# A change to a kernel

A Trainium2 kernel in raw Bass. Each change is traced through the code before it is run; then its result is given, and at the end why.

## The inputs

From the reference program:

~~~python
kernel_name = 'mk_gnn_preln_d2_gnn_r64_76b543'
~~~

The reference program's inputs, by name, type and shape:

~~~text
x: float32 [50000, 256]
src: int32 [12500]
dst: int32 [12500]
edge_attr_16: float32 [12500, 16]
edge_attr_4: float32 [12500, 4]
L0_gnn_W: float32 [256, 256]
L0_gnn_b: float32 [256]
L1_gnn_W_up0: float32 [64, 64]
L1_gnn_W_up1: float32 [64, 64]
L1_gnn_M1: float32 [16, 64]
L1_gnn_M2: float32 [64, 64]
L1_gnn_M3: float32 [64, 64]
L1_gnn_M4: float32 [64, 256]
L1_gnn_W_lin0: float32 [64, 64]
L1_gnn_W_lin1: float32 [64, 64]
L1_gnn_Wsc0: float32 [64, 64]
L1_gnn_Wsc1: float32 [64, 64]
L1_gnn_Wc0: float32 [64, 5]
L1_gnn_Wc1: float32 [64, 4]
L1_gnn_WB0: float32 [64, 64]
L1_gnn_WB1: float32 [64, 64]
L1_gnn_gamma0: float32 [64]
L1_gnn_beta0: float32 [64]
L1_gnn_gamma1: float32 [64]
~~~

## The kernel

This version passes the check below. Parts that the changes do not touch are left out, as marked.

~~~python
from contextlib import ExitStack
import concourse.bass as bass
from concourse import mybir
ALU = mybir.AluOpType
ACT = mybir.ActivationFunctionType
F32 = mybir.dt.float32
BF16 = mybir.dt.bfloat16
F16 = mybir.dt.float16
I32 = mybir.dt.int32
P = 128
N = 50000
E = 12500
D = 256
C = 64
R = 16
J = 4
NG = P * J
G = -(-N // NG)
TAIL = N - (G - 1) * NG
TAILP = TAIL // J
T = -(-E // P)
T += T % 2
S = T // 2
# ... lines 24 to 30 stand in the diff
NOWHERE = 1 << 20
assert TAIL == TAILP * J and 0 < LASTP < T
class Step:
    def __init__(self, b, u, k, n, unroll, looped=False):
        self.b, self.u, self.k, self.n, self.unroll, self.looped = b, u, k, n, unroll, looped
    def at(self, d=0):
        return self.b * self.unroll + (self.u - d)
    def live(self, d=0):
        assert not self.looped or self.k >= d, "more steps have to come before the loop"
        return 0 <= self.k - d < self.n
    def slot(self, d, m):
        return (self.u - d) % m
    def uses(self, d, m):
        return self.b * (self.unroll // m) + (self.u - d) // m + 1
def run(eng, n, skew, body, first=2, unroll=4):
    hi = n // unroll - (1 if n % unroll == 0 else 0)
    for s in range(first * unroll):
        body(Step(s // unroll, s % unroll, s, n, unroll))
    with eng.Fori(first, hi, 1) as b:
        for u in range(unroll):
# ... lines 51 to 59 stand in the diff
    def __init__(self, sem, base=0):
        self.sem, self.base = sem, base
def done(eng, sem, s, d=0, per=1):
    if s.live(d):
        eng.wait_ge(sem.sem, s.at(d) * per + (per + sem.base))
def landed(eng, slots, s, d=0, dmas=1):
    if s.live(d):
        one = slots[s.slot(d, len(slots))]
        eng.wait_ge(one.sem, s.uses(d, len(slots)) * (16 * dmas) + one.base)
def all_landed(eng, slots, n, dmas=1):
    for i, one in enumerate(slots):
        eng.wait_ge(one.sem, 16 * dmas * len(range(i, n, len(slots))) + one.base)
def reused(slots, n, count):
    return [Signal(one.sem, one.base + 16 * len(range(i, n, len(slots)))) for i, one in enumerate(slots)][:count]
class Chain:
    def __init__(self, eng, sem, per=0, i=0, marked=0):
        self.eng, self.sem, self.base, self.per, self.k = eng, sem.sem, i * per + sem.base, per, marked
    def mark(self, instruction):
        self.k += 1
        instruction.then_inc(self.sem, 1)
    def wait(self):
        self.eng.wait_ge(self.sem, self.base + self.k)
    def __call__(self, instruction):
        self.mark(instruction)
        self.wait()
    def end(self):
        assert self.k == self.per, self.k
def build(nc, x, src, dst, ea16, ea4, W, b, Wup0, Wup1, M1, M2, M3, M4, Wlin0, Wlin1, Wsc0, Wsc1,
          Wc0, Wc1, WB0, WB1, gamma0, beta0, gamma1, out):
    with ExitStack() as ctx:
        def sb(name, shape, dt=F32):
            return ctx.enter_context(nc.sbuf_tensor(name, shape, dt))
        def sem(name):
            return ctx.enter_context(nc.semaphore(name))
        def sems(name, n):
            return [Signal(sem(f"{name}{i}")) for i in range(n)]
        def named(prefix, names):
            return {n: Signal(sem(f"{prefix}_{n}")) for n in names.split()}
        def after(signals, names):
            return {n: Signal(signals[n].sem, signals[n].base + S) for n in names.split()}
# ... lines 100 to 108 stand in the diff
        ident = sb("ident", [P, P])
        later = sb("later", [P, 2, 2 * P])
        ones = sb("ones", [P, P])
# ... lines 112 to 127 stand in the diff
        b3 = sb("b3", [3, 2 * D], BF16)
        up_w = sb("up_w", [P, 2, P])
# ... lines 130 to 135 left out
        sc_twice = sb("sc_twice", [P, 2, C])
        cw = sb("cw", [P, 9 * C])
# ... lines 138 to 160 stand in the diff
        onehot = sb("onehot", [P, 2, 2, 2, P + G * J], BF16)
        rbf = sb("rbf", [P, 2, 2, C])
        mlp_t = sb("mlp_t", [P, 4, P])
        tpb = sb("tpb", [P, 2, 2, 4, C])
        big = sb("big", [P, XS, J * D])
# ... lines 166 to 173 left out
        xg, msg_in = (big[:, i:i + 2, :].rearrange("p b (h a d) -> p (b h) a d", h=2, a=2) for i in (4, 6))
# ... lines 175 to 179 left out
        sidx_f = sb("sidx_f", [P, 2])
        sidx = sb("sidx", [P, 4, 2], I32)
# ... lines 182 to 192 left out
        mt, bt = (hb[:, a, 0:2, :].rearrange("p j d -> p (j d)") for a in range(2))
        asb, asq = (x1b[:, :, i * 2 * D:(i + 1) * 2 * D].rearrange("p s (a k c) -> p s a k c", a=2, k=4)
                    for i in range(2))
        vv = sb("vv", [P, 2, C])
# ... lines 197 to 205 stand in the diff
        slot_sum = sb("slot_sum", [P, 5 * C])
        fin = sb("fin", [P, 8, C])
        scale = sb("scale", [P, 4, C])
        bias = sb("bias", [P, C])
        bank = [ctx.enter_context(nc.psum_tensor(f"bank{i}", [P, 512], F32)) for i in range(8)]
# ... lines 211 to 218 left out
        def by_component(rows):
            return rows.rearrange("p (c x) -> p x c", x=3)
        def groups(table):
# ... lines 222 to 228 stand in the diff
            return t[:, bass.ds(s.at(d) * 2, 2)]
# ... lines 230 to 240 stand in the diff
                      (to[P - 1:P, 0:LASTP * w], e[(P - 1) * T:E, :].rearrange("(p t) r -> p (t r)", p=1)),
                      (to[P - 1:P, LASTP * w:T * w], e[E - PAD:E, :].rearrange("(p t) r -> p (t r)", p=1))]
        loads += [(w_in[:, i, :], W[i * P:(i + 1) * P, :]) for i in range(2)]
        loads += [(b_in, b.partition_broadcast(3))]
        for to, w0, w1 in ((up_w, Wup0, Wup1), (lin_w, Wlin0, Wlin1), (sc_w, Wsc0, Wsc1), (wb_w, WB0, WB1)):
# ... lines 246 to 250 left out
        loads += [(cw[:, 0:5 * C], Wc0.rearrange("c k -> (c k)").partition_broadcast(P)),
                  (cw[:, 5 * C:9 * C], Wc1.rearrange("c k -> (c k)").partition_broadcast(P))]
# ... lines 253 to 279 stand in the diff
            if chain != "chain_c":
                e3[chain] = Signal(e1[chain].sem, 2 * S * per)
        n_consts = []
        waited = {nc.gpsimd.engine: sem("waited_pool"), nc.tensor.engine: sem("waited_pe"),
                  nc.vector.engine: sem("waited_dve")}
        def settle(eng):
            eng.sem_inc(waited[eng.engine], 1)
        block = ctx.enter_context(nc.Block())
        @block.gpsimd
        def _(pool):
            g = nc.gpsimd
            n = [0]
            def const(instruction, wait=False):
                n[0] += 1
                instruction.then_inc(pre["consts"].sem, 1)
                if wait:
                    pool.wait_ge(pre["consts"].sem, n[0])
            const(g.memset(ident[:], 0.0), wait=True)
            const(g.affine_select(out=ident[:], in_=ident[:], compare_op=ALU.not_equal, fill=1.0, base=0,
                                  pattern=[[-1, P]], channel_multiplier=1))
            const(g.memset(later[:, 0, :], 1.0))
            const(g.memset(later[:, 1, 0:P], 0.0))
            const(g.memset(later[:, 1, P:2 * P], 1.0), wait=True)
            for a in range(2):
                v = later[:, a, a * P:(a + 1) * P]
                const(g.affine_select(out=v, in_=v, compare_op=ALU.is_gt, fill=0.0, base=0, pattern=[[1, P]],
                                      channel_multiplier=-1))
            const(g.memset(valid[:], 1.0))
            const(g.memset(node_ok[:], 1.0), wait=True)
            const(g.affine_select(out=valid[:], in_=valid[:], compare_op=ALU.is_gt, fill=0.0, base=E,
                                  pattern=[[-1, T]], channel_multiplier=-T))
            v = node_ok[:].rearrange("p (g j) -> p g j", j=J)
            const(g.affine_select(out=v, in_=v, compare_op=ALU.is_gt, fill=0.0, base=N, pattern=[[-NG, G], [-1, J]],
# ... lines 313 to 320 stand in the diff
            n_consts.append(n[0])
            for t in (up_w, lin_w, sc_w, wb_w, zeros, addb):
# ... lines 323 to 327 left out
            def rbf_step(s):
                if s.live():
                    if s.k == 0:
                        pool.wait_ge(pre["consts"].sem, n_consts[1])
                        pool.wait_ge(pre["edges"].sem, EDGES_LOADED)
                    done(pool, cnt["turned0"], s, 2)
                    settle(pool)
                    g.tensor_copy(rbf[:, s.slot(0, 2), :, 0:R],
                                  ea16_sb[:, bass.ds(s.at() * (2 * R), 2 * R)].rearrange("p (a r) -> p a r", a=2)
# ... lines 337 to 375 stand in the diff
                    done(pool, sm["sidx"], s, d)
                    landed(pool, out_sems, s, d + 1, dmas=2)
                    for i in range(2):
                        pool.indirect_dma_start(table, rows_of(sidx[:, s.slot(d, 4), i:i + 1]),
                                                addb[:, s.slot(d, 4), i, :], None,
# ... lines 381 to 387 stand in the diff
            pool.wait_ge(p1["x1"].sem, 2 * (G - 4))
            run_written_out(S, 4, e1_step)
# ... lines 390 to 417 stand in the diff
                    all_landed(pool, y_out, G)
                for i in range(2):
                    t = 2 * s.k + i
# ... lines 421 to 427 stand in the diff
        def _(sp):
            for to, what in edge_loads:
                sp.dma_start(to, what).then_inc(pre["edges"].sem, 16)
            sp.wait_ge(pre["consts"].sem, n_consts[1])
            for to, what in loads:
# ... lines 433 to 450 stand in the diff
                    done(sp, p1["x1"], s, XS, per=2)
                    rows, n = group(x_groups, s)
                    sp.dma_start(big[0:n, s.slot(0, XS), 0:J * D], rows).then_inc(x_in[s.slot(0, XS)].sem, 16)
                if s.live(4):
# ... lines 455 to 460 stand in the diff
                if s.live():
                    done(sp, e2["message"], s, 2)
# ... lines 463 to 476 stand in the diff
                if s.live(4):
                    done(sp, e3["o"], s, 4)
# ... lines 479 to 481 left out
            def p2_step(s):
                if s.k == 0:
                    all_landed(sp, ex_out, S)
                if s.k == 4:
                    for name in ("relu", "m_turned"):
                        sp.wait_ge(e3[name].sem, e3[name].base + S)
                if s.live():
                    done(sp, p2["out"], s, XS, per=2)
                    rows, n = group(x1_groups, s)
                    sp.dma_start(big[0:n, s.slot(0, XS), :], rows).then_inc(y_in[s.slot(0, XS)].sem, 16)
                if s.live(4):
                    done(sp, p2["out"], s, 4, per=2)
                    rows, n = group(out_groups, s, 4)
                    sp.dma_start(rows, x1b[0:n, s.slot(4, 2), 0:J * D]).then_inc(y_out[s.slot(4, 2)].sem, 16)
            run_groups(sp, 4, p2_step)
            all_landed(sp, eo_out, S)
            def f_step(s):
                if s.live():
                    a = s.slot(0, 4)
                    done(sp, f["rows"], s, 4)
                    sp.dma_start(big[:, a, 0:2 * D], edge_o[s.at()]).then_inc(f_in[a].sem, 16)
                    sp.dma_start(big[:, a, 2 * D:4 * D], edge_x[s.at()]).then_inc(f_in[a].sem, 16)
# ... lines 504 to 506 left out
        def _(pe):
            mm = nc.tensor.matmul
            layers = ((cnt["turned0"], bank[2]), (cnt["layer1"], bank[3]), (cnt["layer2"], bank[6]),
                      (cnt["layer3"], bank[7]))
            def count_step(s):
                if s.k == 0:
                    pe.wait_ge(pre["consts"].sem, n_consts[0])
                    pe.wait_ge(pre["mlp"].sem, MLP_LOADED)
# ... lines 515 to 541 left out
            pe.wait_ge(pre["consts"].sem, n_consts[1])
            pe.wait_ge(pre["inputs"].sem, LOADED)
            pe.wait_ge(pre["b3"].sem, 1)
# ... lines 545 to 575 left out
                            pe.wait_ge(p1["x1"].sem, s.at(3) * 2 + q + 1)
# ... lines 577 to 605 left out
            def e1_step(s):
# ... lines 607 to 617 left out
                if s.live(2):
# ... lines 619 to 626 left out
                    last.then_inc(e1["xw"].sem, 1)
# ... lines 628 to 655 left out
                            last = add_product(gram1, i + c, w[:, c * C:(c + 1) * C], h[:, 1 + c * C:1 + (c + 1) * C])
                    last.then_inc(e2["gram"].sem, 1)
# ... lines 658 to 664 stand in the diff
                    done(pe, e3["relu"], s, 2)
                    done(pe, e3["ht"], s, 3)
# ... lines 667 to 675 stand in the diff
                if s.live(4):
                    done(pe, e3["b"], s, 4)
                    done(pe, e3["bt"], s, 5)
                    turn(bsb[:, s.slot(4, 2)].rearrange("p a k c -> p a (k c)"), bank[3], e3["b_turned"])
                if s.live(2):
# ... lines 681 to 686 left out
                    last.then_inc(e3["a_done"].sem, 1)
                if s.live(4):
# ... lines 689 to 697 left out
                    last.then_inc(e3["o_done"].sem, 1)
# ... lines 699 to 708 left out
            mm(bank[3][:, 0:5 * C], ones[0:1, :], row_sb[:], start=True, stop=True).then_inc(fs["sums"].sem, 1)
            pe.wait_ge(fs["weights"].sem, 1)
            def p2_step(s):
# ... lines 712 to 725 left out
        def _(act):
            s_act = nc.scalar.activation
            act.wait_ge(pre["consts"].sem, n_consts[0])
            for to, what in mlp_loads:
                act.dma_start(to, what).then_inc(pre["mlp"].sem, 16)
# ... lines 731 to 748 left out
            act.wait_ge(pre["consts"].sem, n_consts[1])
            act.wait_ge(pre["deg"].sem, 1)
            s_act(deg[:], deg[:], ACT.Sqrt).then_inc(pre["root"].sem, 1)
            act.wait_ge(pre["dinv"].sem, 1)
            act.dma_start(node_tab.rearrange("(g p j) a -> p g (j a)", p=P, j=J),
                          of_node[:].rearrange("p (g j) a -> p g (j a)", j=J)).then_inc(pre["dinv_out"].sem, 16)
            def root(sm, which, k, a, n, s, d=0):
# ... lines 756 to 800 left out
                               ).then_inc(sm["add"].sem, 1)
# ... lines 802 to 822 left out
                    last.then_inc(e1["relu"].sem, 1)
# ... lines 824 to 839 left out
                    last.then_inc(e2["relu"].sem, 1)
# ... lines 841 to 863 left out
            def e3_step(s):
# ... lines 865 to 870 left out
                if s.live(2):
                    done(act, e3["m_turned"], s, 2)
                    done(act, e3["a_done"], s, 3)
                    nc.scalar.copy(mt, bank[1][:]).then_inc(e3["mt"].sem, 1)
# ... lines 875 to 878 left out
                if s.live(4):
                    done(act, e3["b_turned"], s, 4)
                    done(act, e3["o_done"], s, 5)
                    nc.scalar.copy(bt, bank[3][:]).then_inc(e3["bt"].sem, 1)
# ... lines 883 to 890 left out
                if s.live(1):
# ... lines 892 to 896 left out
                    last.then_inc(e3["relu"].sem, 1)
# ... lines 898 to 900 left out
            for i in range(2):
                act.wait_ge(fs["var"].sem, i + 1)
                s_act(fin[:, 6 + i, :], fin[:, 4 + i, :], ACT.Sqrt, bias=eps_col[:]).then_inc(fs["root"].sem, 1)
            def p2_step(s):
# ... lines 905 to 918 left out
                if s.live(1):
                    for j in range(2, J):
                        last = relu_row(hb[:, a, j, :], xj(big, s.slot(1, XS), D)[:, j, :], rs[:, 0, a], j)
                    last.then_inc(p2["relu"].sem, 1)
            run_groups(act, 2, p2_step)
        @block.vector
        def _(dve):
            v = nc.vector
            link = Chain(dve, pre["dve_chain"])
            dve.wait_ge(pre["consts"].sem, n_consts[0])
            dve.wait_ge(pre["edges"].sem, EDGES_LOADED)
# ... lines 930 to 960 stand in the diff
                chain(v.tensor_copy(bf[:, 1, :], f[:, 1, :]))
                chain(v.tensor_tensor(f[:, 2, :], f[:, 1, :], bf[:, 1, :], ALU.subtract))
# ... lines 963 to 980 left out
            dve.wait_ge(pre["inputs"].sem, LOADED)
            dve.wait_ge(pre["consts"].sem, n_consts[1])
# ... lines 983 to 987 left out
            v.tensor_copy(b3[:, D:2 * D], b3[:, 0:D]).then_inc(pre["b3"].sem, 1)
# ... lines 989 to 993 left out
            link(v.tensor_copy(poly_vv[:, 0, :], c0[:, 2]))
            dve.wait_ge(cnt["counted"].sem, S)
# ... lines 996 to 1006 stand in the diff
            link(v.reciprocal(dinv, deg[:]))
            v.tensor_tensor(dinv2[:], dinv, dinv, ALU.mult).then_inc(pre["dinv"].sem, 1)
            dve.wait_ge(pre["dinv"].sem, 1)
# ... lines 1010 to 1027 left out
            def minus_mean(sm, one, a, n):
                one.wait()
                v.scalar_tensor_tensor(out=rs[:, 0, a, 1, 0:n], in0=mv[:, 0, a, 0:n, 0], scalar=-1.0,
                                       in1=rs[:, 0, a, 0, 0:n], op0=ALU.mult, op1=ALU.mult
                                       ).then_inc(sm["norm1" if sm is p1 else "norm"].sem, 1)
                one.end()
            def p1_step(s):
# ... lines 1035 to 1057 left out
                if s.live(2):
                    x1 = xj(x1b, s.slot(2, 2), D)
                    landed(dve, x1_out, s, 4)
                    done(dve, p1["relu2"], s, 4)
                if s.live(3):
                    one.wait()
                    v.scalar_tensor_tensor(out=rs[:, 1, a, 2, :], in0=mv[:, 1, a, :, 0], scalar=-1.0,
                                           in1=rs[:, 1, a, 1, :], op0=ALU.mult, op1=ALU.mult
                                           ).then_inc(p1["norm2"].sem, 1)
# ... lines 1067 to 1069 left out
                if s.live(2):
                    for q in range(2):
                        dve.wait_ge(p1["xw"].sem, s.at(2) * 2 + q + 1)
# ... lines 1073 to 1082 left out
                        last.then_inc(p1["x1"].sem, 1)
# ... lines 1084 to 1111 left out
            def find_last(one, s, d):
                one.wait()
                one.mark(v.scalar_tensor_tensor(out=pair(last_in_pair, s, d), in0=n_later[:], scalar=0.0,
                                                in1=pair(valid, s, d), op0=ALU.is_equal, op1=ALU.mult))
# ... lines 1116 to 1125 stand in the diff
                return moments(sm, "chain_a", 0, [xg[:, s.slot(0, 4), i, 0:D] for i in range(2)], s)
            def take_own(sm, s, index):
                done(dve, sm["others"], s, 2)
                if sm is e2:
                    done(dve, e2["differences"], s, 2)
                    v.tensor_scalar(own[:, s.slot(0, 2), 2:4], pair(index, s), -1.0, None, ALU.mult)
# ... lines 1132 to 1147 stand in the diff
                if s.live(1):
                    norm = one_over(e1, s.slot(1, 2), 2, s, 1)
# ... lines 1150 to 1156 left out
                if s.live(1):
                    last_ones = count_later(e1, s, 1)
                    done(dve, e1["v"], s, 5)
                    c = pair(node_edge, s, 1)
                    v.tensor_tensor(coef[:, s.slot(1, 4), :], c[:, :, 0, 0], c[:, :, 1, 0], ALU.mult
# ... lines 1162 to 1168 stand in the diff
                if s.live():
                    take_own(e2, s, dst_c)
# ... lines 1171 to 1186 left out
                if s.live(2):
                    last_ones = count_later(e2, s, 2)
# ... lines 1189 to 1196 left out
                if message:
                    for i in range(2):
                        v.scalar_tensor_tensor(out=m[:, i, 1:4, :], in0=up[:, i, 1:4, :], scalar=s0[i],
# ... lines 1200 to 1212 stand in the diff
                    for i in range(2):
                        last = v.scalar_tensor_tensor(out=m[:, i, 0, :], in0=up[:, i, 0, :], scalar=s0[i],
# ... lines 1215 to 1226 left out
            def e3_step(s):
                if s.live(1):
                    norm = one_over(e3, s.slot(1, 2), 2, s, 1)
                if s.live():
                    sums = edge_moments(e3, e3_got, s, 2)
                if s.live(1):
# ... lines 1233 to 1239 stand in the diff
                    a = s.slot(3, 2)
                    one = Chain(dve, e3["chain_p"], 6, s.at(3))
# ... lines 1242 to 1269 left out
            dve.wait_ge(e3["summed"].sem, S)
# ... lines 1271 to 1290 left out
            v.tensor_tensor(fin[:, 4, :], fin[:, 1, :], fin[:, 4, :], ALU.subtract).then_inc(fs["var"].sem, 2)
            dve.wait_ge(fs["root"].sem, 2)
# ... lines 1293 to 1300 left out
            v.tensor_tensor(bias[:], g_b[:, 1, :], bias[:], ALU.subtract).then_inc(fs["weights"].sem, 1)
            def p2_step(s):
# ... lines 1303 to 1306 left out
                o, x1 = xj(x1b, s.slot(2, 2), D), xj(big, s.slot(2, XS), D)
# ... lines 1308 to 1326 left out
                    minus_mean(p2, norm, s.slot(0, 2), J)
                if s.live(2):
# ... lines 1329 to 1334 stand in the diff
                    one = Chain(dve, f["chain"], 2, s.at())
                    landed(dve, f_in, s, 0, dmas=2)
                    o, x1, result = f_o[:, a], f_x[:, a], f_rows[a]
# ... lines 1338 to 1347 left out
                    v.tensor_tensor(result[:, :, 0:C], o[:, :, 0:C], x1[:, :, 0:C], ALU.add).then_inc(f["rows"].sem, 1)
# ... lines 1349 to 1369 left out
~~~

## The check

Each version is built for the chip and then run in the instruction-level simulator with its race detector on. The run must end, and the outputs must be finite and agree with the reference within bounds. A version can fail by a data race, a semaphore race, a deadlock, NaN or inf, wrong values, a read of memory that it has not written, or a refusal by the build. The simulator fills memory that was never written with NaN and refuses most reads of bytes that still belong to an earlier tile.

## Change 1, to the kernel above

~~~diff
--- before.py
+++ after.py
@@ -24,7 +24,6 @@
 LASTP = E - (P - 1) * T
 PAD = T - LASTP
 ROW = D + 1
-EDGES = P * T
 EPS = 1e-5
 INV3 = 3.0 ** -0.5
 XS = 8
@@ -51,9 +50,9 @@
             body(Step(b, u, first * unroll + u, n, unroll, looped=True))
     for s in range(hi * unroll, n + skew):
         body(Step(s // unroll, s % unroll, s, n, unroll))
-def run_written_out(n, skew, body):
+def run_written_out(n, skew, body, unroll=4):
     for s in range(n + skew):
-        body(Step(s // 4, s % 4, s, n, 4))
+        body(Step(s // unroll, s % unroll, s, n, unroll))
 def run_groups(eng, skew, body):
     run(eng, G, skew, body, first=1, unroll=XS)
 class Signal:
@@ -100,9 +99,9 @@
         def dram(name, shape, dt=F32):
             return nc.dram_tensor(name, shape, dt, kind="Internal").ap()
         x1_tab = dram("x1_tab", [N + 2 * P, D])
-        msg_tab = dram("msg_tab", [EDGES + 2 * P, D])
+        msg_tab = dram("msg_tab", [N + 2 * P, D])
         claim_tab = dram("claim_tab", [G * NG, 1], I32)
-        node_tab = dram("node_tab", [G * NG, 2])
+        node_tab = dram("node_tab", [G * NG, 3])
         tpw_tab = dram("tpw_tab", [S, P, 2 * D])
         edge_o = dram("edge_o", [S, P, 2 * D])
         edge_x = dram("edge_x", [S, P, 2 * D])
@@ -112,16 +111,17 @@
         ones_bf = sb("ones_bf", [3, P], BF16)
         eps_col = sb("eps_col", [P, 1])
         iota_h = sb("iota_h", [P, G * J], F16)
-        trash_i = sb("trash_i", [P, 2, 2], I32)
-        trash = sb("trash", [P, 2, 2])
+        trash_i = sb("trash_i", [P, 2], I32)
+        trash = sb("trash", [P, 2])
         edge_i = sb("edge_i", [P, T], I32)
         edge_no = sb("edge_no", [P, T])
+        claim_idx = sb("claim_idx", [P, T], I32)
         winner_i = sb("winner_i", [P, T], I32)
         winner = sb("winner", [P, T])
         valid = sb("valid", [P, T])
         vm1 = sb("vm1", [P, T])
         node_ok = sb("node_ok", [P, G * J])
-        zeros = sb("zeros", [P, 2 * D])
+        zeros = sb("zeros", [P, J * D])
         w_sb = sb("w_sb", [P, 2, D])
         b_f = sb("b_f", [3, 3, D])
         b_bf = sb("b_bf", [3, 3, D], BF16)
@@ -138,23 +138,23 @@
         poly = sb("poly", [P, 4, 2, C])
         poly_vv = sb("poly_vv", [P, 1, C])
         g_b = sb("g_b", [P, 3, C])
-        idx3 = sb("idx3", [P, 3, T], I32)
+        idx2 = sb("idx2", [P, 2, T], I32)
         src_c = sb("src_c", [P, T])
         dst_c = sb("dst_c", [P, T])
         src_f = sb("src_f", [P, T])
         dst_f = sb("dst_f", [P, T])
         src_delta = sb("src_delta", [P, T])
-        win_delta = sb("win_delta", [P, T])
+        dst_delta = sb("dst_delta", [P, T])
         int_a = sb("int_a", [P, T], I32)
         int_b = sb("int_b", [P, T], I32)
         lo_d, hi_d, lo_s, hi_s = (sb(n, [P, T]) for n in ("lo_d", "hi_d", "lo_s", "hi_s"))
         last_in_pair = sb("last_in_pair", [P, T])
-        node_edge = sb("node_edge", [P, T, 2, 2])
+        node_edge = sb("node_edge", [P, T, 2, 3])
         final_idx = sb("final_idx", [P, T], I32)
         ea16_sb = sb("ea16_sb", [P, T * R])
         ea4_sb = sb("ea4_sb", [P, T, 4])
         deg = sb("deg", [P, G * J])
-        of_node = sb("of_node", [P, G * J, 2])
+        of_node = sb("of_node", [P, G * J, 3])
         dinv2 = sb("dinv2", [P, G * J])
         alone = sb("alone", [P, G * J])
         no_dst = sb("no_dst", [P, G * J])
@@ -197,9 +197,9 @@
         term = sb("term", [P, 3, 2, 2, C])
         bsb = sb("bsb", [P, 2, 2, 4, C])
         osb = sb("osb", [P, 2, 2, 2 * D])
-        lead_f = sb("lead_f", [P, T])
-        lead = sb("lead", [P, T])
-        lead_now = sb("lead_now", [P, 4, 2])
+        final_f = sb("final_f", [P, T])
+        share = sb("share", [P, T])
+        share_now = sb("share_now", [P, 4, 2])
         g_sb = sb("g_sb", [P, 2, C + 1])
         z_sb = sb("z_sb", [P, 3, C])
         row_sb = sb("row_sb", [1, 5 * C])
@@ -222,7 +222,7 @@
             return (table[0:(G - 1) * NG, :].rearrange("(g p j) d -> g p (j d)", p=P, j=J),
                     table[(G - 1) * NG:N, :].rearrange("(p j) d -> p (j d)", j=J))
         w_in, b_in = hb[:, 0, 0:2, :], hb[0:3, 0, 2, :]
-        x_groups, out_groups, x1_groups = groups(x), groups(out), groups(x1_tab)
+        x_groups, out_groups, x1_groups, msg_groups = (groups(t) for t in (x, out, x1_tab, msg_tab))
         def group(table, s, d=0):
             return (table[1], TAILP) if s.k - d == G - 1 else (table[0][s.at(d)], P)
         def pair(t, s, d=0):
@@ -230,11 +230,11 @@
         def rows_of(index):
             return bass.IndirectOffsetOnAxis(ap=index, axis=0)
         edge_loads, loads, mlp_loads = [], [], []
-        for col, e in ((1, dst), (2, src)):
-            edge_loads += [(idx3[0:P - 16, col, :], e[0:(P - 16) * T].rearrange("(p t) -> p t", t=T)),
-                      (idx3[P - 16:P - 1, col, :], e[(P - 16) * T:(P - 1) * T].rearrange("(p t) -> p t", t=T)),
-                      (idx3[P - 1:P, col, 0:LASTP], e[(P - 1) * T:E].rearrange("(p t) -> p t", p=1)),
-                      (idx3[P - 1:P, col, LASTP:T], e[E - PAD:E].rearrange("(p t) -> p t", p=1))]
+        for col, e in ((0, dst), (1, src)):
+            edge_loads += [(idx2[0:P - 16, col, :], e[0:(P - 16) * T].rearrange("(p t) -> p t", t=T)),
+                      (idx2[P - 16:P - 1, col, :], e[(P - 16) * T:(P - 1) * T].rearrange("(p t) -> p t", t=T)),
+                      (idx2[P - 1:P, col, 0:LASTP], e[(P - 1) * T:E].rearrange("(p t) -> p t", p=1)),
+                      (idx2[P - 1:P, col, LASTP:T], e[E - PAD:E].rearrange("(p t) -> p t", p=1))]
         for to, e, w in ((ea16_sb, ea16, R), (ea4_sb[:].rearrange("p t r -> p (t r)"), ea4, 4)):
             edge_loads += [(to[0:P - 16, :], e[0:(P - 16) * T, :].rearrange("(p t) r -> p (t r)", t=T)),
                       (to[P - 16:P - 1, :], e[(P - 16) * T:(P - 1) * T, :].rearrange("(p t) r -> p (t r)", t=T)),
@@ -253,27 +253,27 @@
         loads += [(g_b[:, i, :], w.partition_broadcast(P)) for i, w in enumerate((gamma0, beta0, gamma1))]
         LOADED, MLP_LOADED = 16 * len(loads), 16 * len(mlp_loads)
         EDGES_LOADED = 16 * len(edge_loads)
-        CLEARED = 16 * (S + 2)
-        pre = named("pre", "dve_chain consts edges mlp inputs prepared b3 claim_cleared cleared deg root dinv dinv_out")
+        CLEARED = 16 * (G + 2)
+        pre = named("pre", "dve_chain consts edges mlp inputs b3 claim_cleared claim_ready cleared deg root dinv dinv_out")
         cnt = named("cnt", "rbf onehot counted turned0 act0 layer1 act1 layer2 act2 layer3 act3 layer4 weights")
         tpw_out = sems("tpw_out", 2)
         p1 = named("p1", "chain_a chain_b chain_m chain_n stats1 root1 norm1 relu1 turned ht xw x1 stats2 root2 norm2 "
                          "relu2 gram")
-        x_in, x1_out, claim_out, node_in, win_in = (sems("x_in", XS), sems("x1_out", 2), sems("claim_out", 1), sems("node_in", 1),
-                                                   sems("win_in", 1))
+        x_in, x1_out, node_in = sems("x_in", XS), sems("x1_out", 2), sems("node_in", 1)
+        claim_out, win_in = sems("claim_out", 1), sems("win_in", 1)
         e1 = named("e1", "own others chain_a chain_b chain_c eq sidx coef stats root norm relu turned ht xw v "
                          "merged add")
         e1_got, e1_out = sems("e1_got", 4), sems("e1_out", 1)
         e2 = named("e2", "differences chain_m weighted up gram message")
         e2 |= after(e1, "own others eq sidx stats root norm relu turned ht merged add")
         e2_got, e2_out, tp_in = sems("e2_got", 4), sems("e2_out", 1), sems("tp_in", 2)
-        e3 = named("e3", "chain_p chain_l lead lead_now m_turned mt a_done a b b_turned bt o_done o summed")
+        e3 = named("e3", "chain_p chain_l share_now m_turned mt a_done a b b_turned bt o_done o summed")
         e3 |= after(e2, "stats root norm relu turned ht")
         e3_got, eo_out, ex_out, msg_got = sems("e3_got", 4), sems("eo_out", 2), sems("ex_out", 4), sems("msg_got", 4)
         fs = named("fs", "chain grams grams_end products z sums var root weights")
         p2 = named("p2", "biased chain_a chain_b stats root norm relu turned ht y out")
         y_in, y_out = reused(x_in, G, XS), sems("y_out", 2)
-        f = named("f", "chain rows")
+        f = named("f", "chain ends rows")
         f_in, f_out = reused(y_in, G, 4), sems("f_out", 4)
         for chain, per in (("chain_a", 1), ("chain_b", 1), ("chain_c", 3)):
             e2[chain] = Signal(e1[chain].sem, S * per)
@@ -313,8 +313,7 @@
                                   channel_multiplier=-J))
             const(g.iota(iota_h[:], pattern=[[1, G * J]], base=0, channel_multiplier=0,
                          allow_small_or_imprecise_dtypes=True))
-            for i, end in enumerate((N, EDGES)):
-                const(g.iota(trash_i[:, i, :], pattern=[[P, 2]], base=end, channel_multiplier=1))
+            const(g.iota(trash_i[:], pattern=[[P, 2]], base=N, channel_multiplier=1))
             const(g.iota(edge_i[:], pattern=[[1, T]], base=0, channel_multiplier=T))
             for t in (m_sb, rbf):
                 const(g.memset(t[:], 0.0))
@@ -337,39 +336,22 @@
                                   ).then_inc(cnt["rbf"].sem, 1)
             run(pool, S, 0, rbf_step)
             def pace(n):
-                if n % 4 == 0 and n // 4 > 3:
-                    pool.wait_ge(p1["x1"].sem, 2 * (n // 4 - 3))
-            def claim_step(s):
+                if n % 2 == 0 and n // 2 > 3:
+                    pool.wait_ge(p1["x1"].sem, 2 * (n // 2 - 3))
+            def node_step(s):
                 t = s.k
-                if t == 0:
-                    pool.wait_ge(pre["prepared"].sem, 1)
-                    pool.wait_ge(pre["claim_cleared"].sem, 16)
-                    pool.wait_ge(p1["x1"].sem, 2)
-                pace(3 * t)
-                landed(pool, claim_out, s, 1)
-                pool.indirect_dma_start(claim_tab, rows_of(idx3[:, 0, t:t + 1]), edge_i[:, t:t + 1],
-                                        None).then_inc(claim_out[0].sem, 16)
-                if t == 0:
-                    pool.wait_ge(pre["dinv_out"].sem, 16)
                 for i in range(2):
-                    pace(3 * t + 1 + i)
-                    pool.indirect_dma_start(node_edge[:, t, i, :], None, node_tab, rows_of(idx3[:, i + 1, t:t + 1])
+                    pace(2 * t + i)
+                    pool.indirect_dma_start(node_edge[:, t, i, :], None, node_tab, rows_of(idx2[:, i, t:t + 1])
                                             ).then_inc(node_in[0].sem, 16)
-            run_written_out(T, 0, claim_step)
-            def winner_step(s):
-                t = s.k
-                pace(3 * T + t)
-                pool.indirect_dma_start(winner_i[:, t:t + 1], None, claim_tab, rows_of(idx3[:, 1, t:t + 1])
-                                        ).then_inc(win_in[0].sem, 16)
-            all_landed(pool, claim_out, T)
-            run_written_out(T, 0, winner_step)
-            def gather(got_sems, s, which, table, free):
-                landed(pool, got_sems, s, 4, dmas=2)
-                free(s)
+            pool.wait_ge(pre["dinv_out"].sem, 16)
+            run_written_out(T, 0, node_step)
+            def gather(got_sems, s, which, table, to, d=0):
+                landed(pool, got_sems, s, d + 4, dmas=2)
                 for i in range(2):
-                    t = 2 * s.k + i
-                    pool.indirect_dma_start(xg[:, s.slot(0, 4), i, :], None, table, rows_of(idx3[:, which, t:t + 1])
-                                            ).then_inc(got_sems[s.slot(0, 4)].sem, 16)
+                    t = 2 * (s.k - d) + i
+                    pool.indirect_dma_start(to[:, s.slot(d, 4), i, :], None, table, rows_of(idx2[:, which, t:t + 1])
+                                            ).then_inc(got_sems[s.slot(d, 4)].sem, 16)
             def scatter_add(sm, out_sems, s, d, table):
                 if s.live(d):
                     done(pool, sm["add"], s, d)
@@ -381,7 +363,8 @@
                                                 compute_op=ALU.add).then_inc(out_sems[0].sem, 16)
             def e1_step(s):
                 if s.live():
-                    gather(e1_got, s, 1, x, lambda s: done(pool, e1["relu"], s, 4))
+                    done(pool, e1["relu"], s, 4)
+                    gather(e1_got, s, 0, x, xg)
                 if s.k == 4:
                     all_landed(pool, x1_out, G)
                 scatter_add(e1, e1_out, s, 4, x1_tab)
@@ -390,28 +373,46 @@
             all_landed(pool, e1_out, S, dmas=2)
             def e2_step(s):
                 if s.live():
-                    gather(e2_got, s, 2, x1_tab, lambda s: done(pool, e2["relu"], s, 4))
+                    done(pool, e2["relu"], s, 4)
+                    gather(e2_got, s, 1, x1_tab, xg)
                 scatter_add(e2, e2_out, s, 5, msg_tab)
             pool.wait_ge(pre["cleared"].sem, CLEARED)
             run_written_out(S, 5, e2_step)
-            def e3_free(s):
-                done(pool, e3["relu"], s, 4)
-                landed(pool, ex_out, s, 4)
             def e3_step(s):
                 if s.live():
-                    gather(e3_got, s, 1, x1_tab, e3_free)
+                    done(pool, e3["relu"], s, 4)
+                    landed(pool, ex_out, s, 4)
+                    gather(e3_got, s, 0, x1_tab, xg)
+                if s.k == 2:
+                    all_landed(pool, e2_out, S, dmas=2)
+                if s.live(2):
+                    done(pool, e3["m_turned"], s, 6)
+                    gather(msg_got, s, 0, msg_tab, msg_in, 2)
             pool.wait_ge(e3["relu"].sem, e3["relu"].base)
             all_landed(pool, e2_got, S, dmas=2)
-            run_written_out(S, 0, e3_step)
+            run_written_out(S, 2, e3_step)
             def p2_step(s):
+                if s.live():
+                    for t in (2 * s.k, 2 * s.k + 1):
+                        if t < T:
+                            if t > 0:
+                                pool.wait_ge(claim_out[0].sem, 16 * t)
+                            pool.indirect_dma_start(claim_tab, rows_of(claim_idx[:, t:t + 1]), edge_i[:, t:t + 1],
+                                                    None).then_inc(claim_out[0].sem, 16)
+                        else:
+                            if t == T:
+                                pool.wait_ge(claim_out[0].sem, 16 * T)
+                            pool.indirect_dma_start(winner_i[:, t - T:t - T + 1], None, claim_tab,
+                                                    rows_of(idx2[:, 0, t - T:t - T + 1])).then_inc(win_in[0].sem, 16)
                 if s.live(1):
                     done(pool, p2["relu"], s, 1)
-                    settle(pool)
                     x1 = xj(big, s.slot(1, XS), D)[:, :, 0:C]
                     g.tensor_tensor(x1, x1, bias[:].unsqueeze(1).to_broadcast([P, J, C]), ALU.add
                                     ).then_inc(p2["biased"].sem, 1)
+            pool.wait_ge(pre["claim_cleared"].sem, 16)
+            pool.wait_ge(pre["claim_ready"].sem, 1)
             pool.wait_ge(fs["weights"].sem, 1)
-            run_groups(pool, 1, p2_step)
+            run_written_out(G, 1, p2_step, XS)
             def f_step(s):
                 done(pool, f["rows"], s, 0)
                 if s.k == 0:
@@ -421,7 +422,7 @@
                     pool.indirect_dma_start(out, rows_of(final_idx[:, t:t + 1]), f_rows[s.slot(0, 4)][:, i, :],
                                             None, bounds_check=N - 1, oob_is_err=False
                                             ).then_inc(f_out[s.slot(0, 4)].sem, 16)
-            pool.wait_ge(e3["lead"].sem, 1)
+            pool.wait_ge(f["ends"].sem, 5)
             run_written_out(S, 0, f_step)
             all_landed(pool, f_out, S, dmas=2)
         @block.sync
@@ -433,18 +434,14 @@
                 sp.dma_start(to, what).then_inc(pre["inputs"].sem, 16)
             sp.dma_start(claim_tab.rearrange("(p a) d -> p (a d)", p=P),
                          node_ok[:].bitcast(I32)).then_inc(pre["claim_cleared"].sem, 16)
-            for table, end in ((msg_tab, EDGES), (x1_tab, N)):
-                sp.dma_start(table[end:end + 2 * P, :].rearrange("(p a) d -> p (a d)", p=P),
+            for table in (msg_tab, x1_tab):
+                sp.dma_start(table[N:N + 2 * P, :].rearrange("(p a) d -> p (a d)", p=P),
                              zeros[:, 0:2 * D]).then_inc(pre["cleared"].sem, 16)
-            m = msg_tab[0:EDGES, :].rearrange("(p t) d -> p (t d)", t=T)
             def tpw_step(s):
                 if s.live(4):
                     done(sp, cnt["weights"], s, 4)
                     sp.dma_start(tpw_tab[s.at(4)], tpb[:, s.slot(4, 2)].rearrange("p a k c -> p (a k c)")
                                  ).then_inc(tpw_out[s.slot(4, 2)].sem, 16)
-                if s.live():
-                    n = 2 * D
-                    sp.dma_start(m[:, bass.ds(s.at() * n, n)], zeros[:, 0:n]).then_inc(pre["cleared"].sem, 16)
             run(sp, S, 4, tpw_step)
             def p1_step(s):
                 if s.live():
@@ -455,6 +452,8 @@
                     done(sp, p1["x1"], s, 4, per=2)
                     rows, n = group(x1_groups, s, 4)
                     sp.dma_start(rows, x1b[0:n, s.slot(4, 2), :]).then_inc(x1_out[s.slot(4, 2)].sem, 16)
+                    rows, n = group(msg_groups, s, 4)
+                    sp.dma_start(rows, zeros[0:n, :]).then_inc(pre["cleared"].sem, 16)
             run_groups(sp, 4, p1_step)
             all_landed(sp, tpw_out, S)
             def tp_step(s):
@@ -463,14 +462,8 @@
                     sp.dma_start(tpb[:, s.slot(0, 2)].rearrange("p a k c -> p (a k c)"),
                                  tpw_tab[s.at()]).then_inc(tp_in[s.slot(0, 2)].sem, 16)
             run(sp, S, 0, tp_step)
-            all_landed(sp, e2_out, S, dmas=2)
-            msg_rows = msg_tab[0:EDGES, :].rearrange("(p t) d -> p (t d)", t=T)
             def e3_step(s):
                 if s.live():
-                    done(sp, e3["m_turned"], s, 4)
-                    sp.dma_start(msg_in[:, s.slot(0, 4)].rearrange("p a d -> p (a d)"),
-                                 msg_rows[:, bass.ds(s.at() * (2 * D), 2 * D)]
-                                 ).then_inc(msg_got[s.slot(0, 4)].sem, 16)
                     landed(sp, e3_got, s, 0, dmas=2)
                     sp.dma_start(edge_x[s.at()], xg[:, s.slot(0, 4)].rearrange("p a d -> p (a d)")
                                  ).then_inc(ex_out[s.slot(0, 4)].sem, 16)
@@ -658,7 +651,7 @@
             run(pe, S, 4, e2_step)
             def e3_step(s):
                 if s.live(2):
-                    landed(pe, msg_got, s, 2)
+                    landed(pe, msg_got, s, 2, dmas=2)
                     done(pe, e3["mt"], s, 3)
                     turn(msg_in[:, s.slot(2, 4)], bank[1], e3["m_turned"])
                 if s.live(2):
@@ -667,9 +660,9 @@
                     turn(h2[:, s.slot(2, 2), :, 1:ROW], bank[0], e3["turned"])
                 if s.live(6):
                     done(pe, e3["o"], s, 6)
-                    done(pe, e3["lead_now"], s, 6)
-                    for i in range(2):
-                        last = mm(bank[7][0:1, 0:5 * C], lead_now[:, s.slot(6, 4), i:i + 1],
+                    done(pe, e3["share_now"], s, 6)
+                    for i in range(2):
+                        last = mm(bank[7][0:1, 0:5 * C], share_now[:, s.slot(6, 4), i:i + 1],
                                   osb[:, s.slot(6, 2), i, 0:5 * C],
                                   start=(s.k == 6 and i == 0), stop=(s.k == S + 5 and i == 1))
                     last.then_inc(e3["summed"].sem, 1)
@@ -930,31 +923,31 @@
             v.tensor_copy(trash[:], trash_i[:])
             v.tensor_copy(edge_no[:], edge_i[:])
             v.tensor_scalar(vm1[:], valid[:], -1.0, None, ALU.add)
-            v.tensor_copy(dst_f[:], idx3[:, 1, :])
-            link(v.tensor_copy(src_f[:], idx3[:, 2, :]))
+            v.tensor_copy(dst_f[:], idx2[:, 0, :])
+            link(v.tensor_copy(src_f[:], idx2[:, 1, :]))
             v.tensor_tensor(dst_c[:], dst_f[:], valid[:], ALU.mult)
             link(v.tensor_tensor(src_c[:], src_f[:], valid[:], ALU.mult))
-            link(v.scalar_tensor_tensor(out=idx3[:, 0, :], in0=vm1[:], scalar=-float(N + P - 1), in1=dst_c[:],
+            link(v.scalar_tensor_tensor(out=claim_idx[:], in0=vm1[:], scalar=-float(N + P - 1), in1=dst_c[:],
                                         op0=ALU.mult, op1=ALU.add))
             v.tensor_tensor(dst_c[:], dst_c[:], vm1[:], ALU.add)
             v.tensor_tensor(src_c[:], src_c[:], vm1[:], ALU.add)
-            def from_trash(delta, index, end):
+            def from_trash(delta, index):
                 for i in range(2):
                     last = v.tensor_scalar(delta[:].rearrange("p (s a) -> p a s", a=2)[:, i],
                                            index[:].rearrange("p (s a) -> p a s", a=2)[:, i],
-                                           trash[:, end, i:i + 1], None, ALU.subtract)
+                                           trash[:, i:i + 1], None, ALU.subtract)
                 return last
-            from_trash(src_delta, src_f, 0)
-            for col, lo, hi in ((1, lo_d, hi_d), (2, lo_s, hi_s)):
-                link(v.tensor_scalar(int_a[:], idx3[:, col, :], 2, P - 1, ALU.logical_shift_right, ALU.bitwise_and))
+            from_trash(src_delta, src_f)
+            from_trash(dst_delta, dst_f).then_inc(pre["claim_ready"].sem, 1)
+            for col, lo, hi in ((0, lo_d, hi_d), (1, lo_s, hi_s)):
+                link(v.tensor_scalar(int_a[:], idx2[:, col, :], 2, P - 1, ALU.logical_shift_right, ALU.bitwise_and))
                 link(v.tensor_copy(lo[:], int_a[:]))
                 link(v.tensor_tensor(lo[:], lo[:], valid[:], ALU.mult))
                 v.tensor_tensor(lo[:], lo[:], vm1[:], ALU.add)
-                v.tensor_scalar(int_a[:], idx3[:, col, :], 9, 2, ALU.logical_shift_right, ALU.logical_shift_left)
-                link(v.tensor_scalar(int_b[:], idx3[:, col, :], J - 1, None, ALU.bitwise_and))
+                v.tensor_scalar(int_a[:], idx2[:, col, :], 9, 2, ALU.logical_shift_right, ALU.logical_shift_left)
+                link(v.tensor_scalar(int_b[:], idx2[:, col, :], J - 1, None, ALU.bitwise_and))
                 link(v.tensor_tensor(int_a[:], int_a[:], int_b[:], ALU.bitwise_or))
                 link(v.tensor_copy(hi[:], int_a[:]))
-            v.tensor_copy(int_b[:], int_a[:]).then_inc(pre["prepared"].sem, 1)
             def three_parts(chain, f, bf, to):
                 chain(v.tensor_copy(bf[:, 0, :], f[:, 0, :]))
                 chain(v.tensor_tensor(f[:, 1, :], f[:, 0, :], bf[:, 0, :], ALU.subtract))
@@ -996,11 +989,13 @@
             ends, starts = bank[0][:, 0:G * J], bank[1][:, 0:G * J]
             v.tensor_scalar(deg[:], ends, 1.0, None, ALU.add).then_inc(pre["deg"].sem, 1)
             v.tensor_scalar(no_dst[:], ends, 0.0, None, ALU.is_equal)
-            dinv, w_src = of_node[:, :, 0], of_node[:, :, 1]
+            dinv, w_src, w_dst = (of_node[:, :, i] for i in range(3))
             v.tensor_scalar(w_src, starts, 1.0, None, ALU.max)
+            link(v.tensor_scalar(w_dst, ends, 1.0, None, ALU.max))
             link(v.scalar_tensor_tensor(out=alone[:], in0=starts, scalar=0.0, in1=node_ok[:], op0=ALU.is_equal,
                                         op1=ALU.mult))
             v.tensor_tensor(alone[:], alone[:], no_dst[:], ALU.mult)
+            v.reciprocal(w_dst, w_dst)
             link(v.reciprocal(w_src, w_src))
             link(v.tensor_tensor(w_src, w_src, no_dst[:], ALU.mult))
             dve.wait_ge(pre["root"].sem, 1)
@@ -1116,10 +1111,10 @@
             def offset(one, s, d, delta):
                 one.wait()
                 one.mark(v.tensor_tensor(sidx_f[:], pair(last_in_pair, s, d), pair(delta, s, d), ALU.mult))
-            def scatter_to(sm, one, out_sems, s, d, end):
+            def scatter_to(sm, one, out_sems, s, d):
                 one.wait()
                 landed(dve, out_sems, s, d + 4, dmas=2)
-                v.tensor_tensor(sidx[:, s.slot(d, 4), :], sidx_f[:], trash[:, end, :], ALU.add).then_inc(sm["sidx"].sem, 1)
+                v.tensor_tensor(sidx[:, s.slot(d, 4), :], sidx_f[:], trash[:], ALU.add).then_inc(sm["sidx"].sem, 1)
                 one.end()
             def edge_moments(sm, got_sems, s, dmas):
                 landed(dve, got_sems, s, 0, dmas=dmas)
@@ -1132,16 +1127,7 @@
                 v.tensor_copy(own[:, s.slot(0, 2), 0:2], pair(index, s)).then_inc(sm["own"].sem, 1)
                 done(dve, sm["own"], s, 0)
             dve.wait_ge(node_in[0].sem, 16 * 2 * T)
-            dve.wait_ge(win_in[0].sem, 16 * T)
-            one = Chain(dve, e3["chain_l"])
-            one(v.tensor_copy(winner[:], winner_i[:]))
-            from_trash(win_delta, winner, 1)
-            one(v.tensor_tensor(lead_f[:], winner[:], edge_no[:], ALU.is_equal))
-            one(v.tensor_tensor(lead[:], lead_f[:], valid[:], ALU.mult))
-            one(v.scalar_tensor_tensor(out=lead_f[:], in0=dst_f[:], scalar=-float(NOWHERE), in1=lead[:],
-                                       op0=ALU.add, op1=ALU.mult))
-            one(v.tensor_scalar(final_idx[:], lead_f[:], float(NOWHERE), None, ALU.add))
-            v.tensor_scalar(lead_f[:], lead[:], 1.0, None, ALU.mult).then_inc(e3["lead"].sem, 1)
+            Chain(dve, e3["chain_l"])(v.tensor_tensor(share[:], node_edge[:, :, 0, 2], valid[:], ALU.mult))
             def e1_step(s):
                 if s.live():
                     take_own(e1, s, src_c)
@@ -1162,7 +1148,7 @@
                                     ).then_inc(e1["coef"].sem, 1)
                     find_last(last_ones, s, 1)
                     offset(last_ones, s, 1, src_delta)
-                    scatter_to(e1, last_ones, e1_out, s, 1, 0)
+                    scatter_to(e1, last_ones, e1_out, s, 1)
             run(dve, S, 1, e1_step)
             def e2_step(s):
                 message = s.live(3)
@@ -1200,13 +1186,13 @@
                                                in1=w[:, i, 2:3, :].to_broadcast([P, 3, C]), op0=ALU.mult,
                                                op1=ALU.mult)
                 if s.live(2):
-                    offset(last_ones, s, 2, win_delta)
+                    offset(last_ones, s, 2, dst_delta)
                 if message:
                     one.wait()
                     v.tensor_tensor(dot[:], dot[:], products[:, :, 2, :], ALU.add)
                     one.mark(v.tensor_tensor(outer[:], tmp_a[:].unsqueeze(2).to_broadcast([P, 2, 3, C]), s1, ALU.mult))
                 if s.live(2):
-                    scatter_to(e2, last_ones, e2_out, s, 2, 1)
+                    scatter_to(e2, last_ones, e2_out, s, 2)
                 if message:
                     one.wait()
                     v.tensor_tensor(tmp_b[:], w[:, :, 3, :], dot[:], ALU.mult)
@@ -1233,7 +1219,7 @@
                     minus_mean(e3, norm, s.slot(1, 2), 2)
                 if s.live(3):
                     done(dve, e3["summed"], s, 7)
-                    v.tensor_copy(lead_now[:, s.slot(3, 4), :], pair(lead, s, 3)).then_inc(e3["lead_now"].sem, 1)
+                    v.tensor_copy(share_now[:, s.slot(3, 4), :], pair(share, s, 3)).then_inc(e3["share_now"].sem, 1)
                 if s.live():
                     mean_variance(e3, sums, "stats", 0, s.slot(0, 2), 2)
                 if s.live(3):
@@ -1329,6 +1315,14 @@
                     add_scalars(1)
                     add_vectors(1)
             run_groups(dve, 2, p2_step)
+            dve.wait_ge(win_in[0].sem, 16 * T)
+            one = Chain(dve, f["ends"])
+            one(v.tensor_copy(winner[:], winner_i[:]))
+            one(v.tensor_tensor(final_f[:], winner[:], edge_no[:], ALU.is_equal))
+            one(v.tensor_tensor(winner[:], final_f[:], valid[:], ALU.mult))
+            one(v.scalar_tensor_tensor(out=final_f[:], in0=dst_f[:], scalar=-float(NOWHERE), in1=winner[:],
+                                       op0=ALU.add, op1=ALU.mult))
+            one.mark(v.tensor_scalar(final_idx[:], final_f[:], float(NOWHERE), None, ALU.add))
             def f_step(s):
                 if s.live():
                     a = s.slot(0, 4)
~~~

### Trace

1. The diff, in order.
- Constants: EDGES is removed, and `run_written_out` gains `unroll`.
- DRAM: msg_tab becomes [N+2P, D] and node_tab gets 3 columns.
- SBUF: trash loses an axis; claim_idx is new; zeros becomes [P, 1024]; idx3 becomes idx2 (0 = dst, 1 = src); win_delta becomes dst_delta; node_edge and of_node go to 3 columns; lead becomes share and final_f.
- Semaphores: `prepared` is replaced by `claim_ready`; e3 loses `lead` and has `share_now`; f gains `ends`; CLEARED is 16*(G+2).
- Pool: claims and winners move into p2; nodes are gathered alone; e3 gathers msg rows; p2 is written out and loses `settle`.
- SP: clears msg_tab in p1 and no longer loads msg_in.
- PE: `dmas=2` on msg_got, and share_now as the operand.
- DVE: index preparation, w_dst, dst scatter offsets, share, and the `ends` chain.

2. Sizes. G = ceil(50000/512) = 98, T = 98, S = 49, TAIL = 336, TAILP = 84. LASTP = 54 and PAD = 44. So 2G = 2T = 196, which the new p2 loop depends on.

3. Does p2 issue every claim and winner? Step k takes t = 2k and 2k+1. Step 0 gives t = 0, 1; step 48 gives 96, 97, the last claims; step 49 gives winners 0, 1; step 97 gives t = 195, winner column 97. Claim t waits `claim_out[0].sem, 16 * t`, so one claim is in flight at a time. At t = 98 the wait is 1568, all claims landed. DVE waits `win_in[0].sem, 16 * T` = 1568, the full total, so mixed increments cannot satisfy it early.

4. Are the claim operands ready? claim_idx is written by DVE under `link`, which waits. `claim_ready` is incremented by the later `from_trash(dst_delta, dst_f)`, whose returned instruction is the second one. Pool waits for it and for `claim_cleared`. A padding edge has vm1 = -1 and dst_c = 0, giving 50127, below G*NG = 50176. claim_tab holds 50176 = 128 * 392 words, matching node_ok. DVE subtracts vm1 from dst_c only after the link, so the index is not disturbed.

5. Is msg_tab zero before additions? SP's p1 step writes `zeros[0:n, :]` to `rows` at live(4): 98 DMAs of [128, 1024], the last [84, 1024]. With the two trash clears that is 100 DMAs, 1600, equal to CLEARED. `group` takes k-d == 97 only in written-out steps, since hi = 12 and the loop's k is 8..15. Pool waits CLEARED before any e2 scatter. The zeros memset itself is in lines left out; SP waits n_consts[1], and the printed list names zeros after n_consts[0].

6. Can two scatter rows collide? e2 takes `take_own(e2, s, dst_c)`, and the offset is now dst_delta = dst - trash. sidx is dst for the last equal edge of the pair, otherwise N + i*128 + p, distinct for each of the 256 edges. Top index is 50255 in a table of 50256 rows. Successive pairs wait `landed(pool, out_sems, s, d + 1, dmas=2)`. Accumulates therefore never overlap on a row, as the Trainium skill's DMA page demands for accumulating DMAs.

7. The new msg gather. At k = 2 Pool waits e2_out at 16*2*49 = 1568, so every accumulation has landed. msg(0) goes to slot 0. At k = 6, msg(4) reuses slot 0 after m_turned(0) and after msg_got of step 0. The final trip, k = 50, handles 48. PE waits `landed(pe, msg_got, s, 2, dmas=2)`: 32 per use, two DMAs per use. Padding edges gather a real dst row, which was cleared.

8. Could the SP-to-Pool move close a cycle? Pool step s waits relu(s-4) and ex_out(s-4), then m_turned(s-6). ACT computes relu(s-4) in its step s-3, after at most m_turned(s-5), whose gather Pool issued in step s-3. SP's ex_out(s-4) follows at most o(s-8), whose message is older still. All required messages were issued earlier on Pool. SP's removed wait, `all_landed(sp, e2_out...)`, protected only the msg load printed there; Pool has that wait now.

9. Buffers behind msg_in, big slots 6 and 7. Their last p1 groups are 94 and 95; `all_landed(pool, x1_out, G)` in e1 implies those finished. In p2, SP loads slot 4 onward only after all e3 relu and m_turned. Other aliases of big may be in lines left out, but the e2_out wait still precedes the first msg write.

10. Node weights. `w_dst` = max(ends, 1) is linked, then reciprocated. `link(v.reciprocal(w_src...))` follows on DVE and waits, before `dinv` is incremented. ACT sends 3 columns after dinv. The gather shapes are [P, 3] from 3-column rows. share = node_edge[:, :, 0, 2] * valid is 1/indegree; summed over a node's edges it counts its o once, which the former lead flag did. Reciprocal rounding is near 1e-7. The extra PSUM read of bank 0 precedes DVE's p1, on whose norms PE's p1 products depend.

11. Pacing. The last n multiple of 2 is 194: wait 2*(97-3) = 188 of 196 increments. p1 has no printed need for these gathers. The node gathers wait dinv_out, so node_tab is written. idx2 is now written only by the edge loads, which Pool waited for.

12. Does removing `settle` expose the bias add? `done(pool, p2["relu"], s, 1)` stands immediately ahead of `g.tensor_tensor`, and all values are now plain integers: group 0 waits base+1, group 97 base+98. The add reads big and bias; bias is covered by `fs["weights"]`. The Trainium skill does not say what an extra increment after a wait would add; the wait itself gives the order. Claims in the same step depend only on earlier claims, so p2 slows but cannot stall.

13. The ending. Four chained steps plus one mark make 5, and Pool waits `f["ends"].sem, 5`. winner is reused as the lead flag after its reader is waited for. (dst - 2^20)*lead + 2^20 is exact in fp32, and non-leads fall beyond N-1 under `oob_is_err=False`. Every edge has an o row and a gathered x1 row, so any winner serves.

14. Space. zeros +2048, of_node +1568, node_edge +784, claim_idx +392, idx2 -392, trash -16: about 4.3 KiB more per partition. The total cannot be formed from the printed lines. Semaphore names balance: one removed in e3, one added in f, one renamed in pre.

15. Weighing. The riskiest new access is the msg_tab gather into msg_in; `all_landed(pool, e2_out, S, dmas=2)` and the m_turned wait at distance 6 close it. The remaining doubts are unseen space and the dropped `settle`; neither follows to a failure. The forecast is a pass.

Verdict before the run: it passes the check (chance of passing: 82 in 100).

### Result

The version passed the check. It also gave the right result on a Trainium2 chip.

## Why change 1 passed

A near version failed with a data race:

~~~text
RaceCondition: Single-core race (core 0)
READ(big) without proper synchronization with prior op WRITE(big) that updates x_in7 to 208, but this READ only waited on x_in7 >= 192. The prior op is SDMA packets on HWDGE queue of SP (qSPDynamicHW) engines 0,1,2,3,4,5,6,7,8,9,10,11,12,13,14,15 (#547 on engine 0).
Prior Instruction I-5069 :  SP DMACopy out=[dt.float32@big_set+7168:[[8192, 128], [1, 1024]]] in=[dt.float32@x1_tab_set+917504:[[1024, 128], [1, 1024]]] queue=qSPDynamicHW mode=Copy oob_is_err=True cce_op=AluOpType.bypass single_packet=False ant_dge_precooked=True  update:S[x_in7]+=16
[cut]
~~~

From that version to this one:

~~~diff
--- before.py
+++ after.py
@@ -51,7 +51,7 @@
     for s in range(hi * unroll, n + skew):
         body(Step(s // unroll, s % unroll, s, n, unroll))
-def run_written_out(n, skew, body):
+def run_written_out(n, skew, body, unroll=4):
     for s in range(n + skew):
-        body(Step(s // 4, s % 4, s, n, 4))
+        body(Step(s // unroll, s % unroll, s, n, unroll))
 def run_groups(eng, skew, body):
     run(eng, G, skew, body, first=1, unroll=XS)
@@ -413,5 +413,5 @@
             pool.wait_ge(pre["claim_ready"].sem, 1)
             pool.wait_ge(fs["weights"].sem, 1)
-            run_written_out(G, 1, p2_step)
+            run_written_out(G, 1, p2_step, XS)
             def f_step(s):
                 done(pool, f["rows"], s, 0)
~~~

The easiest break was the move of Pool's p2 from `run_groups`, whose unroll is XS = 8, to `run_written_out`. The bias add picks its buffer with `s.slot(1, XS)`, which is `(self.u - d) % m`. Here u is the step modulo the unroll, so the slot is right only if the unroll is a multiple of 8. `run_written_out(G, 1, p2_step, XS)` keeps that: at k = 4, u = 4 and the slot is 3, which holds group 3.

With the near version's fixed `s % 4`, k = 1 to 3 still give slots 0 to 2. At k = 4, u = 0 and -1 % 8 = 7.

The message fits. The write I-5069 goes to `big_set+7168` = 7 * 1024, from `x1_tab_set+917504` = 7 * 131072, so it is group 7's load into slot 7. p1 gave x_in7 12 loads, or 192; this load makes 208. The read had waited only for 192. It is cut from the message, but is likely Pool's add at k = 4.

`done(pool, p2["relu"], s, 1)` could not help. `at` gives 3 under either unroll, so the wait named group 3 while the operand was slot 7.

The rule comes from the code's `slot`; the message confirms the missing wait.

The trace in hindsight. The forecast was right, but the place where the near version broke was not examined. Step 12 comes closest: it closes the bias add by its wait values, group 0 at base+1 and group 97 at base+98, which hold. Those values are the same under an unroll of 4, so they do not show that `s.slot(1, XS)` is the awaited buffer. Step 15 names the msg_tab gather as riskiest; no run shown broke there.

One detail is false: step 4 says that DVE subtracts vm1 from dst_c, while `v.tensor_tensor(dst_c[:], dst_c[:], vm1[:], ALU.add)` adds it. Its point, that this comes only after the link, stands. 

Steps 5, 9, 10 and 14 rested partly on left-out lines. The build and simulator pass settle the space doubt of step 14 and, for that run, the dropped `settle`. The chip run shows a right result there, no more.

To carry over. When a step body moves to another loop driver, recompute each `slot(d, m)` at the first trip past the driver's unroll and check that the unroll is a multiple of m; a wait built from `at` can stay right while the buffer index goes wrong.
